# A change to a kernel

A Trainium2 kernel in Tile. Each change is traced through the code before it is run; then its result is given, and at the end why.

## The kernel

This version passes the check below. Parts that the changes do not touch are left out, as marked.

~~~python
from contextlib import ExitStack
import concourse.bass as bass
import concourse.tile as tile
from concourse import mybir
from concourse._compat import with_exitstack
F32 = mybir.dt.float32
AF = mybir.ActivationFunctionType
ALU = mybir.AluOpType
AX = mybir.AxisListType
PSUM = bass.MemoryType.PSUM
P = 128
B, S, D = 64, 32, 256
NT = B * S // P
NG = NT // 4
KC = D // P
NKV, DC = 257, 64
NH = 16
NE = 8
NS = NT + NE - 1
NR = NE * B * S + NE * P
DP = D + 4
FE = 3072
# ... lines 23 to 29 left out
def bc(ap, axis, n):
    shape = list(ap.shape)
    shape.insert(axis, n)
    return ap.unsqueeze(axis).to_broadcast(shape)
@with_exitstack
def perceiver_kernel(ctx: ExitStack, tc: tile.TileContext, a: dict, out: bass.AP):
    nc = tc.nc
    const = ctx.enter_context(tc.tile_pool(name="const", bufs=1))
    xtp = ctx.enter_context(tc.tile_pool(name="xtp", bufs=2))
    xnp = ctx.enter_context(tc.tile_pool(name="xnp", bufs=4))
    small = ctx.enter_context(tc.tile_pool(name="small", bufs=4))
    dram = ctx.enter_context(tc.tile_pool(name="dram", bufs=1, space=bass.MemoryType.DRAM))
    wc = ExitStack()
    wab = ExitStack()
    wd = ExitStack()
    wcp = wc.enter_context(tc.tile_pool(name="wcp", bufs=1, side="right"))
    wabp = wab.enter_context(tc.tile_pool(name="wabp", bufs=1, side="right"))
    wa = ExitStack()
    wap = wa.enter_context(tc.tile_pool(name="wap", bufs=1, side="right"))
    def weight(pool, name, shape):
        return pool.tile(shape, F32, name=name)
    def sm(name, shape):
        return small.tile(shape, F32, tag=name.split("_")[0], name=name)
    cst = const.tile([P, C_N], F32, name="cst")
    xf = [const.tile([P, DP], F32, tag=f"x{t}", name=f"x{t}") for t in range(NT)]
    xs = [x[:, :D] for x in xf]
    for t in range(4):
        nc.sync.dma_start(xs[t], a["x"][t * P : (t + 1) * P, :])
# ... lines 58 to 75 left out
        src_ = a["ctxa"].rearrange("d (t c) -> d t c", c=P)[:, 4 * g : 4 * g + 4, :]
        nc.sync.dma_start(ctxa[0:DC, 4 * g : 4 * g + 4, :], src_)
        nc.sync.dma_start(ctxa[DC:P, 4 * g : 4 * g + 4, 0:64], src_[:, :, 64:P])
    load_ctxa(0)
    a_o = weight(wap, "a_o", [P, KC, D])
# ... lines 81 to 90 stand in the diff
    m8 = cst[:, C_M8 : C_M8 + 8]
    m4 = cst[:, C_M4 : C_M4 + 4]
    caus = cst[:, C_CAUS : C_CAUS + S]
    desc = cst[:, C_DESC : C_DESC + 16]
    pad = const.tile([P, DP], F32, name="pad")
    def write_pad(n_):
        nc.vector.memset(pad, 0.0)
        nc.vector.memset(pad[:, D : D + 1], 2.0 * B * S)
        r0 = n_ * NE * P
        nc.sync.dma_start(
            srt[r0 : r0 + NE * P].rearrange("(j p) c -> p j c", p=P), bc(pad, 1, NE)
        )
    srt = dram.tile([NR, DP], F32, name="srt")
# ... lines 104 to 111 left out
    def rstd_of(mv, n, name, power=False):
        if power:
            rs = sm(f"lnr_{name}", [P, n])
            nc.gpsimd.tensor_scalar(rs, mv[:, :, 1], EPS, None, ALU.add)
            nc.gpsimd.tensor_tensor(rs, rs, mhalf[:, 0:n], ALU.pow)
            return rs
        ve = sm(f"lnv_{name}", [P, n])
        nc.vector.tensor_scalar_add(ve, mv[:, :, 1], EPS)
        sd = sm(f"lns_{name}", [P, n])
        nc.scalar.activation(sd, ve, AF.Sqrt)
        rs = sm(f"lnr_{name}", [P, n])
        nc.vector.reciprocal(rs, sd)
        return rs
    def stats(mv_slot, src, name):
        st = sm(f"lnb_{name}", [P, 6])
        nc.vector.bn_stats(st, src)
        nc.vector.bn_aggr(mv_slot, st)
    def ln_scale(mv, name, twice=False, power=False):
        rs = rstd_of(mv, 4, name, power)
        if twice:
            v2 = sm(f"lnw_{name}", [P, 4, 2])
            nc.vector.tensor_tensor(v2[:, :, 1], mv[:, :, 1], rs, ALU.mult)
            nc.vector.tensor_tensor(v2[:, :, 1], v2[:, :, 1], rs, ALU.mult)
            rs2 = rstd_of(v2, 4, f"{name}b", power)
            nc.vector.tensor_tensor(rs2, rs2, rs, ALU.mult)
            rs = rs2
        sh = sm(f"lnh_{name}", [P, 4])
        nc.vector.scalar_tensor_tensor(sh, mv[:, :, 0], -1.0, rs, ALU.mult, ALU.mult)
        return rs, sh
    def ln_out(x_, rs, sh, i, name, act=False):
        y = xnp.tile([P, D], F32, tag="xn", name=f"xn_{name}_{i}")
# ... lines 143 to 156 left out
    def ln_group(g, name, twice=False, act=False, power=False):
        mv = sm(f"lnm_{name}{g}", [P, 4, 2])
# ... lines 159 to 162 left out
    def norm(g, part, name, mvs, lat):
# ... lines 164 to 171 left out
        else:
            if part == 2:
                mv, rs = mvs[g]
# ... lines 175 to 180 left out
    def transposed(xn, ps, g, name, gain=None):
        xT = xtp.tile([P, KC, 512], F32, tag="xT", name=f"xT_{name}{g}")
        for k in range(KC):
            tp = ps.tile([P, 512], F32, tag="mm", name=f"tp_{name}{g}_{k}")
# ... lines 185 to 193 left out
    def transposed_part(xn, xT, ps, k, name):
        tp = ps.tile([P, 512], F32, tag="mm", name=f"tp_{name}_{k}")
# ... lines 196 to 212 left out
    def heads_on_partitions(s, ps, t, work, name):
        pt = ps.tile([P, 512], F32, tag="PT", name=f"ptp_{name}{t}")
        sf = s.rearrange("p h k -> p (h k)")
        for c in range(4):
            nc.tensor.transpose(pt[:, c * P : (c + 1) * P], sf[:, c * P : (c + 1) * P], ident)
        pT = work.tile([P, 4, P], F32, tag="pT", name=f"pT_{name}{t}")
        nc.scalar.copy(pT.rearrange("p c q -> p (c q)"), pt)
        return pT
# ... lines 221 to 251 left out
    mbp = mbw.enter_context(tc.tile_pool(name="mbp", bufs=8))
# ... lines 253 to 259 left out
        xT = latT[g]
# ... lines 261 to 264 left out
            kv_ps = ps.tile([P, D], F32, tag="mm", name=f"kvp{g}_{i}")
# ... lines 266 to 286 left out
        kT_ps = ps.tile([P, 512], F32, tag="mm", name=f"kTp{g}")
# ... lines 288 to 292 left out
    with tc.tile_pool(name="wA", bufs=2) as work, tc.tile_pool(
        name="psA", bufs=1, space=PSUM
    ) as ps1, tc.tile_pool(
        name="psA2", bufs=2, space=PSUM
    ) as ps2, tc.manual_schedule(engines={mybir.EngineType.PE}):
# ... lines 298 to 305 left out
        feats, sc, vals, turned, ctxo = {}, {}, {}, {}, {}
        def group(g, part):
# ... lines 308 to 313 left out
            if part == 0:
                feats[g][2] = transposed(lat.pop(g), ps2, g, "a")
            qT, kd, xT = feats[g]
            for o in range(KC):
                osl = slice(o * P, (o + 1) * P)
                if part == 1:
                    q_ps = ps2.tile([P, 512], F32, tag="mm", name=f"qa{g}_{o}")
# ... lines 321 to 324 left out
                    nc.scalar.copy(qT[:, o, :], q_ps)
                if part == 2:
                    k_ps = ps2.tile([P, 512], F32, tag="mm", name=f"ka{g}_{o}")
# ... lines 328 to 341 left out
        def score(t):
            g, i = divmod(t, 4)
            qT, kd, _ = feats[g]
            s_ps = ps1.tile([P, 4, 512], F32, tag="S", name=f"S_a{t}")
            scores(s_ps, qT, kd, i)
            sc[t] = softmax_rows(s_ps, t, work, "a")
        def power(t):
            nc.scalar.activation(sc[t], sc[t], AF.Exp)
        def share(t):
            s = sc[t]
            su = sm(f"su_a{t}", [P, NH])
            nc.vector.tensor_reduce(su, s, AX.X, ALU.add)
# ... lines 354 to 359 stand in the diff
            for jj in range(2):
                for z in range(2):
                    zs = slice(64 * z, 64 * z + 64)
                    for r in range(4):
                        nc.tensor.matmul(
                            v_ps[z][32 * r : 32 * r + 32, jj * D : (jj + 1) * D],
                            ctxa[zs, t, jj * S : (jj + 1) * S],
                            a_kv[zs, D : 2 * D],
                            start=True,
                            stop=True,
                            tile_position=(64 * z, 32 * r),
                        )
            for z in range(2):
                for jj in range(2):
                    nc.vector.tensor_tensor(
                        vd[:, 2 * z + jj],
                        v_ps[z][:, jj * D : (jj + 1) * D].rearrange(
                            "p (c h d) -> p c h d", c=4, h=4
                        ),
                        bc(bc(m4, 2, 16), 1, 4),
                        ALU.mult,
                    )
        def gather(t):
            pT, vd = turned.pop(t), vals.pop(t)
            o_ps = ps1.tile([P, KC, P], F32, tag="o", name=f"oa{t}")
            for j in range(4):
                for c in range(4):
                    p0 = 64 * (c % 2)
                    nc.tensor.matmul(
                        o_ps[p0 : p0 + 64, c // 2, j * S : (j + 1) * S],
                        vd[:, j, c].rearrange("p h d -> p (h d)"),
                        pT[:, c, j * S : (j + 1) * S],
# ... lines 392 to 395 left out
            nc.scalar.copy(oT, o_ps)
            if 2 <= t < 10:
                z, h4 = divmod(t - 2, 4)
# ... lines 399 to 409 left out
        def project(t):
            oT = ctxo.pop(t)
            y_ps = ps1.tile([P, D], F32, tag="o", name=f"ya{t}")
# ... lines 413 to 417 left out
        warm = ps2.tile([P, 256], F32, tag="mm", name="warm")
        zero = work.tile([P, 256], F32, tag="s", name="zero")
        nc.vector.memset(zero, 0.0)
        for _ in range(18):
# ... lines 422 to 461 left out
    def choose_turn(g, ps, work):
        xn = choice[g]
        xT = choice[g] = work.tile([P, KC, 512], F32, tag="xTr", name=f"xTr{g}", bufs=1)
        for k in range(KC):
            tp = ps.tile([P, 512], F32, tag="mm", name=f"tpr{g}_{k}")
# ... lines 467 to 472 left out
    def choose_blocks(g, ps, work):
        xT = choice[g]
        lg = work.tile([P, 4, 16], F32, tag="lg", name=f"lgc{g}", bufs=1)
        l_ps = ps.tile([P, 4, 16], F32, tag="mm", name=f"lpc{g}")
# ... lines 477 to 490 left out
        su = sm(f"suc_{g}", [P, 4])
# ... lines 492 to 516 left out
        mT_ps = ps.tile([16, 512], F32, tag="mm", name=f"mTp{g}")
# ... lines 518 to 540 left out
    def output(g, hs, i, ps, tag):
        y_ps = ps.tile([P, D], F32, tag=tag, name=f"yc{g}_{i}")
# ... lines 543 to 599 left out
    with tc.tile_pool(name="wB", bufs=2) as work, tc.tile_pool(
        name="psB", bufs=1, space=PSUM
    ) as ps1, tc.tile_pool(name="psB2", bufs=2, space=PSUM) as ps2, tc.manual_schedule(
        engines={
# ... lines 604 to 608 left out
    ):
# ... lines 610 to 640 left out
            q_ps = ps2.tile([P, 2, 256], F32, tag="mm", name=f"qb{pair}_{h2}")
# ... lines 642 to 662 left out
        def similar(t):
# ... lines 664 to 666 left out
            s_ps = ps1.tile([P, 512], F32, tag="S", name=f"Sb{t}")
# ... lines 668 to 688 left out
        def scale(t):
            s_ps, rq = sims[t]
            nc.vector.reciprocal(rq, rq)
            pT = sims[t] = work.tile([P, 512], F32, tag="pT", name=f"pTb{t}")
            nc.vector.tensor_tensor(pT, s_ps, rq, ALU.mult)
        def power(t):
            nc.scalar.activation(sims[t], sims[t], AF.Exp)
        def share(t):
            pT = sims[t]
# ... lines 698 to 702 left out
        def gather(t):
            g, i = divmod(t, 4)
            kv, pT = keys[g][1], sims.pop(t)
            oT = ctxo[t] = work.tile([P, NH, P], F32, tag="oT", name=f"oTb{t}", bufs=1)
            av = [ps1.tile([P, 512], F32, tag="W", name=f"avb{t}_{j}", bufs=4) for j in range(4)]
            for j in range(4):
                jsl = slice(j * S, (j + 1) * S)
                nc.tensor.matmul(av[j], kv[jsl, i, P:], pT[jsl, :], start=True, stop=True)
            for j in range(4):
                jsl = slice(j * S, (j + 1) * S)
                avr = av[j].rearrange("p (h q) -> p h q", h=NH)
                if j % 2 == 0:
                    nc.vector.tensor_copy(oT[:, :, jsl], avr)
                else:
                    nc.scalar.copy(oT[:, :, jsl], avr)
        def project(t):
            oT = ctxo.pop(t)
            y_ps = outs[t] = ps1.tile([P, D], F32, tag="y", name=f"yb{t}")
# ... lines 721 to 724 left out
        def norm_stats(t):
            mv = sm(f"lnm_bo{t}", [P, 1, 2])
# ... lines 727 to 732 left out
        def norm_out(t):
            y_ps, mv, sd = outs.pop(t)
# ... lines 735 to 746 left out
        AHEAD = 10
        fetch(0, work)
        keys_norm(1)
        for n_ in range(AHEAD):
# ... lines 751 to 783 left out
        def spread(g):
            mb = []
            for f in range(8):
                mb.append(mbp.tile([P, 512], F32, tag="mb", name=f"mb{g}_{f}"))
# ... lines 788 to 793 left out
        for f, (slot, place) in enumerate(
            ((13, 2), (13, 3), (14, 0), (14, 1), (14, 2), (14, 3), (15, 0), (15, 1))
        ):
            at(slot, place, lambda f=f: ff_hidden(f))
        for i, (slot, place) in enumerate(((15, 2), (15, 3), (16, 0), (16, 1))):
# ... lines 799 to 801 left out
        for t in range(NT + 1):
            parts = [AHEAD + 4 * t + z for z in range(4)]
# ... lines 804 to 849 left out
    w1 = wd1.enter_context(tc.tile_pool(name="wD1", bufs=1))
    with tc.tile_pool(name="wC", bufs=2) as work, tc.tile_pool(
        name="psC", bufs=2, space=PSUM
    ) as ps2, tc.manual_schedule(
        engines={mybir.EngineType.PE, mybir.EngineType.Activation}
    ):
# ... lines 856 to 975 left out
        xT = xT_c1
# ... lines 977 to 979 left out
        for g in range(1, NG):
            hs = []
            for f in range(8):
                hs.append(work.tile([P, 512], F32, tag="h", name=f"hc{g}_{f}", bufs=9))
                hidden(g, f, xT, mb[f], hs[f], ps2, "h")()
            if g == 1:
                mb = spread(2)
                xn = ln_group(2, "c", power=True)
# ... lines 988 to 990 left out
            if g == 3:
                xn = ln_group(0, "d", power=True)
# ... lines 993 to 998 left out
            for i in range(4):
                output(g, hs, i, ps2, "y")
                if (g, i) == (1, 1):
                    xT = transposed(xn, ps2, 2, "c")
# ... lines 1003 to 1007 left out
                if g == 3 and i == 0:
                    latT[0] = transposed(xn, ps2, 0, "d")
# ... lines 1010 to 1019 left out
    with mbw, wd1:
        wd.close()
        wc.close()
        wep = ctx.enter_context(tc.tile_pool(name="wep", bufs=1, side="right"))
        with tc.tile_pool(name="wD", bufs=2) as work, tc.tile_pool(
            name="psD", bufs=1, space=PSUM
# ... lines 1026 to 1032 stand in the diff
                e_w.tile([P, 4, 4, 4, NH + 1], F32, name=f"vde{z}", bufs=1) for z in range(3)
            ]
            def e_values():
                for vd_ in vd:
                    nc.gpsimd.memset(vd_, 0.0)
# ... lines 1038 to 1040 left out
            def e_bias(t):
                x4 = xs[t].rearrange("p (c h d) -> p c h d", c=4, h=4)
                bv = vec[:, V_BV : V_BV + DC].rearrange("p (c d) -> p c d", c=4)
                nc.gpsimd.tensor_tensor(x4, x4, bc(bv, 2, 4), ALU.add)
# ... lines 1045 to 1048 left out
                    xtp.tile([P, KC, 512], F32, tag="xT", name=f"xT_e{g}"),
                )
            def e_features(g, part, o, ps):
# ... lines 1052 to 1054 left out
                q_ps = ps.tile([P, 512], F32, tag="mm", name=f"qe{g}_{o}_{part}")
# ... lines 1056 to 1076 left out
            NB = B
# ... lines 1078 to 1121 left out
            def score(b):
                ct = rot[b // 4][0]
                qT = queries[b // 8]
                probs[b] = pb = work.tile([P, 2, 2, NKV], F32, tag="pp", name=f"pp{b}", bufs=3)
                for u in range(2):
                    s_ps = ps2.tile([P, 2, 512], F32, tag="S", name=f"Sd{b}_{u}")
                    for hh in range(2):
                        hs = slice(64 * hh, 64 * hh + 64)
# ... lines 1130 to 1138 left out
                    pp = pb[:, u]
# ... lines 1140 to 1158 left out
            def turn(b):
                pT = work.tile([P, 2, 512], F32, tag="pT", name=f"pTd{b}")
                for c in range(2):
                    pt = ps2.tile([P, 512], F32, tag="PT", name=f"pt{b}_{c}")
# ... lines 1163 to 1178 left out
            def gather(b):
                t, j = divmod(b, 4)
                if j == 0:
                    ctxo[t] = work.tile([P, 8, P], F32, tag="co", name=f"co{t}")
                na, (pT, o_ps) = rot[t][1], probsT.pop(b)
                for c in range(2):
                    for hh in range(2):
                        nc.tensor.matmul(
                            o_ps[64 * hh : 64 * hh + 64, 0, :],
                            na[:, j, c, :],
                            pT[:, c, hh * 256 : (hh + 1) * 256],
                            start=(c == 0),
                            stop=(c == 1),
                        )
                nc.vector.tensor_copy(
                    ctxo[t][:, :, j * S : (j + 1) * S],
                    o_ps[:, 0, :].rearrange("p (r q) -> p r q", r=8),
                )
            def project(t):
                co = ctxo.pop(t)
                y_ps = ps1.tile([P, D], F32, tag="mm", name=f"yd{t}")
# ... lines 1200 to 1221 left out
                        latT[g] = xtp.tile([P, KC, 512], F32, tag="xT", name=f"xT_d{g}")
# ... lines 1223 to 1237 left out
            for b in range(NB + 2):
# ... lines 1239 to 1260 left out
                if b == 16:
# ... lines 1262 to 1276 left out
                    for z, v0 in enumerate((V_BQ, V_BK)):
# ... lines 1278 to 1289 left out
    fwp = ctx.enter_context(tc.tile_pool(name="fwp", bufs=1))
    fw = fwp.tile([P, NE * FE], F32, name="fw")
    def load_expert(e, n_):
        key, k_ = (("f_wg", KC), ("f_wu", KC), ("f_wd", 4))[n_]
        c0 = e * FE + n_ * 1024
        nc.vector.memset(fw[:, c0 : c0 + 1], 0.0)
        nc.sync.dma_start(
            fw[:, c0 : c0 + 1024].rearrange("p (k i) -> p k i", k=k_),
            a[key][e].rearrange("(k p) i -> p k i", p=P),
        )
    w1 = ctx.enter_context(tc.tile_pool(name="wF1", bufs=1))
# ... lines 1301 to 1314 left out
    ntile = numbers("ntile", [[1, NS]], 0, NS)
    token = numbers("token", [[P, NT]], 1, NT)
    base = numbers("base", [[B * S, NE]], 0, NE)
    oh = w1.tile([P, NT, NE], F32, name="oh")
    cum = w1.tile([P, NT + 1, NE], F32, name="cum")
    nc.vector.memset(cum[:, 0, :], 0.0)
    done = w1.tile([P, NE], F32, name="done")
    nc.vector.memset(done, 0.0)
# ... lines 1323 to 1359 stand in the diff
        for i in range(n_):
            nc.tensor.transpose(
                tp[:, i * P : (i + 1) * P], xn[i][:, k * P : (k + 1) * P], ident
            )
        nc.scalar.copy(xT[:, k, :], tp)
    def route(ts, ps, tag):
        n_, t0 = len(ts), ts[0]
        xT = rows.pop(ts)[1]
        l_ps = ps.tile([P, n_, NE], F32, tag=tag, name=f"lpf{t0}")
        for i in range(n_):
            for k in range(KC):
                nc.tensor.matmul(
                    l_ps[:, i, :],
                    xT[:, k, i * P : (i + 1) * P],
                    f_r[:, k, :],
                    start=(k == 0),
                    stop=(k == KC - 1),
                )
        rt = sm(f"rtf_{t0}", [P, n_, NE])
        nc.scalar.activation(rt, l_ps, AF.Exp, scale=-1.0)
        nc.vector.tensor_scalar_add(rt, rt, 1.0)
        nc.vector.reciprocal(rt, rt)
        mx = sm(f"mxf_{t0}", [P, n_])
        nc.vector.tensor_reduce(mx, rt, AX.X, ALU.max)
        nc.vector.tensor_tensor(rt, rt, bc(mx, 2, NE), ALU.is_equal)
        nc.vector.tensor_tensor(rt, rt, bc(desc[:, 0:NE], 1, n_), ALU.mult)
        m2 = sm(f"m2f_{t0}", [P, n_])
        nc.vector.tensor_reduce(m2, rt, AX.X, ALU.max)
        nc.vector.tensor_tensor(oh[:, t0 : t0 + n_, :], rt, bc(m2, 2, NE), ALU.is_equal)
        for i, t in enumerate(ts):
            nc.vector.tensor_add(cum[:, t + 1, :], cum[:, t, :], oh[:, t, :])
            nc.gpsimd.tensor_copy(xf[t][:, D + 1 : D + 2], mx[:, i : i + 1])
    def places(ts, ps, tag):
        n_ = len(ts)
        gs = slice(ts[0], ts[0] + n_)
        rank = ps.tile([P, n_ * NE], F32, tag=tag, name=f"rank{ts[0]}")
        nc.tensor.matmul(
            rank, tri, oh[:, gs, :].rearrange("p t e -> p (t e)"), start=True, stop=False
        )
        nc.tensor.matmul(
            rank, one, cum[:, gs, :].rearrange("p t e -> p (t e)"), start=False, stop=True
        )
        sl = sm(f"slr_{ts[0]}", [P, n_, NE])
        nc.vector.tensor_tensor(
            sl, rank.rearrange("p (t e) -> p t e", e=NE), bc(base, 1, n_), ALU.add
        )
        nc.vector.tensor_tensor(sl, sl, oh[:, gs, :], ALU.mult)
        slf = sm(f"slf_{ts[0]}", [P, n_])
        nc.vector.tensor_reduce(slf, sl, AX.X, ALU.add)
        for i, t in enumerate(ts):
            place[t] = slf[:, i : i + 1]
    def send(t):
        nc.vector.tensor_copy(slots[:, t : t + 1], place.pop(t))
        d = nc.gpsimd.indirect_dma_start(
            out=srt,
            out_offset=bass.IndirectOffsetOnAxis(ap=slots[:, t : t + 1], axis=0),
            in_=xf[t],
            in_offset=None,
        ).ins
# ... lines 1419 to 1426 stand in the diff
        n_t = w1.tile([P, NE, NT], F32, tag="n_t", name=f"n_t{n_tok}")
        nc.vector.tensor_tensor(
            n_t, bc(cnt, 2, NT), bc(n128 if last else n128e, 1, NE), ALU.is_gt
# ... lines 1430 to 1436 stand in the diff
        L = NE - 1
        te = w1.tile([P, n, L], F32, tag="te", name=f"te{n_tok}")
        nc.vector.tensor_tensor(
            te, bc(ntile[:, 0:n], 2, L), bc(upto[:, 0:L], 1, n), ALU.is_ge
        )
        tef = w1.tile([P, n], F32, tag="tef", name=f"tef{n_tok}")
        nc.vector.tensor_reduce(tef, te, AX.X, ALU.add)
        tei = w1.tile([P, n], I32, name=f"tei{n_tok}")
        nc.vector.tensor_scalar_mul(tef, tef, float(FE))
# ... lines 1446 to 1459 stand in the diff
        rowi = w1.tile([P, n], I32, name=f"rowi{n_tok}")
        nc.vector.tensor_copy(rowi, row)
        if not last:
            nc.vector.tensor_scalar(upto, upto, float(n), 0.0, ALU.subtract, ALU.max)
            nc.vector.tensor_sub(left, left, upto)
            nc.vector.tensor_scalar_max(left, left, 0.0)
            nc.vector.tensor_add(done, done, left)
# ... lines 1467 to 1479 stand in the diff
            if g >= NG or part == 3:
                return []
            if part == 0:
                e_group_start(g)
# ... lines 1484 to 1487 left out
            return [lambda o=o: e_features(g, part, o, ps2) for o in range(KC)]
        def bias(g, part):
            for i in range(2 * part, 2 * part + 2):
                e_bias(4 * g + i)
# ... lines 1492 to 1498 stand in the diff
            nc.scalar.activation(sc[t], sc[t], AF.Exp)
        def values(t):
            g, i = divmod(t, 4)
            v_ps = ps1.tile([P, 4, DC], F32, tag="v", name=f"ve{t}")
            for j in range(4):
                for k in range(KC):
                    for r in range(4):
                        nc.tensor.matmul(
                            v_ps[32 * r : 32 * r + 32, j, :],
                            feats[g][2][:, k, i * P + j * S : i * P + (j + 1) * S],
                            e_v[:, k, :],
                            start=(k == 0),
                            stop=(k == KC - 1),
                        )
            return v_ps
        def place_values(t, v_ps):
            for r in range(4):
                rs = slice(32 * r, 32 * r + 32)
                dst = vd[t % 3][rs].rearrange("p j c h d -> p (j c) h d")[:, :, r, :NH]
                src = v_ps[rs].rearrange("p j (c d) -> p (j c) d", c=4)
                if r == 0:
                    nc.vector.tensor_copy(dst, src)
                else:
                    nc.scalar.copy(dst, src)
        def gather(t):
            pT = turned.pop(t)
            o_ps = ps1.tile([P, NH, NH + 1], F32, tag="o", name=f"oe{t}")
            for c in range(4):
                for j in range(4):
                    nc.tensor.matmul(
                        o_ps[j * S : (j + 1) * S, 4 * c : 4 * c + 4, :],
                        pT[:, c, j * S : (j + 1) * S],
                        vd[t % 3][:, j, c].rearrange("p h d -> p (h d)"),
                        start=True,
                        stop=True,
                    )
            ri = sm(f"ri_e{t}", [P, NH])
            nc.vector.reciprocal(ri, o_ps[:, :, NH])
            on = work.tile([P, D], F32, tag="on", name=f"one{t}", bufs=1)
            nc.vector.tensor_tensor(
# ... lines 1539 to 1558 stand in the diff
        power(0)
# ... lines 1560 to 1750 stand in the diff
    c[:, C_ID : C_ID + P] = np.eye(P)
    c[:, C_BLK : C_BLK + P] = (p[:, None] // S) == (p[None, :] // S)
    c[:, C_M8 : C_M8 + 8] = (p[:, None] // 16) == np.arange(8)
    c[:, C_M4 : C_M4 + 4] = (p[:, None] // S) == np.arange(4)
# ... lines 1755 to 1757 left out
    inv = f(1.0) / np.power(f(10000.0), np.arange(0, DC, 2, dtype=f) / f(DC), dtype=f)
    fr = np.arange(NKV, dtype=f)[:, None] * inv[None, :]
    sin = np.repeat(np.sin(fr), 2, axis=-1)
    cos = np.repeat(np.cos(fr), 2, axis=-1)
# ... lines 1762 to 1773 left out
def kernel(**inputs):
# ... lines 1775 to 1778 left out
    ctx = i["ctx_512"]
# ... lines 1780 to 1787 left out
    vecs[:, V_BK : V_BK + KC] = np.repeat(i["L1_attn_bk"], 4, axis=0).reshape(KC, P).T
    ctxn = np.zeros((B, NKV + 1, DC), dt)
    ctxn[:, :NKV] = ctx
    arrays = {
# ... lines 1792 to 1794 left out
        "x": i["x"].reshape(B * S, D),
        "ctxa": ctx[:, :S, :].transpose(2, 0, 1).reshape(DC, B * S),
        "ctxT": ctx[:, _key_order(np), :].transpose(2, 0, 1),
# ... lines 1798 to 1831 left out
~~~

## The check

Each version is built for the chip and then run in the instruction-level simulator with its race detector on. The run must end, and the outputs must be finite and agree with the reference within bounds. A version can fail by a data race, a semaphore race, a deadlock, NaN or inf, wrong values, a read of memory that it has not written, or a refusal by the build. The simulator fills memory that was never written with NaN and refuses most reads of bytes that still belong to an earlier tile. Tile gives a tile its slot at its first write; tiles of one tag take their slots in the order in which the code first writes them, while other ready work may be reordered; a deadlock over slots is found when the kernel is built. The race detector takes semaphore waits and drains, with what follows from them, as order. Queue order serves between TensorE's matmuls and transposes, except in the row-tile case below; on another engine it does not order a compute instruction's write after an earlier compute instruction's read, whatever the distance. It also counts as data races, when nothing orders them, two engines on one PSUM bank and 32-partition quadrant, reads included; two matmuls from different row tiles of one tiling mode into one bank and quadrant; and two Pool instructions in which different Q7 cores both read or both write the same 16 partitions, the cores being counted from each operand's start partition. A wait on an engine's compute instruction covers its earlier compute instructions. Most reads of SBUF or PSUM bytes last written under another tensor's name are refused, padding included.

## Change 1, to the kernel above

~~~diff
--- before.py
+++ after.py
@@ -81,10 +81,14 @@
     nc.sync.dma_start(a_o, a["a_woT"].rearrange("(k p) o -> p k o", p=P))
     vec = const.tile([P, V_N], F32, name="vec")
     nc.sync.dma_start(vec, a["vecs"])
-    for t in range(4, NT):
+    for t in range(4, 8):
         nc.sync.dma_start(xs[t], a["x"][t * P : (t + 1) * P, :])
     for g in range(1, NG):
         load_ctxa(g)
+    def load_x(g, sign):
+        for t in range(4 * g, 4 * g + 4):
+            nc.gpsimd.tensor_copy(xs[t][:, 0:1], sign[:, 0:1])
+            nc.sync.dma_start(xs[t], a["x"][t * P : (t + 1) * P, :])
     nc.sync.dma_start(cst[:, C_COST:], a["consts"][:, C_COST:])
     ident = cst[:, C_ID : C_ID + P]
     blk = cst[:, C_BLK : C_BLK + P]
@@ -354,6 +358,8 @@
             ri = sm(f"ri_a{t}", [P, NH])
             nc.vector.reciprocal(ri, su)
             nc.gpsimd.tensor_tensor(s, s, bc(ri, 2, S), ALU.mult)
+            if t < 2:
+                load_x(2 + t, su)
         def values(t):
             vd = vals[t] = work.tile([P, 4, 4, 4, NH], F32, tag="vd", name=f"vda{t}", bufs=3)
             v_ps = [ps2.tile([P, 512], F32, tag="mm", name=f"va{t}_{z}") for z in range(2)]
@@ -1026,7 +1032,7 @@
         ) as ps1, tc.tile_pool(
             name="psD2", bufs=2, space=PSUM
         ) as ps2, tc.manual_schedule(engines={mybir.EngineType.PE}):
-            we0 = ExitStack()
+            we0 = ctx.enter_context(ExitStack())
             e_w = we0.enter_context(tc.tile_pool(name="wE0", bufs=2, side="right"))
             feats = {}
             vd = [
@@ -1323,37 +1329,41 @@
     slots = w1.tile([P, NT], mybir.dt.uint32, name="slots")
     for t in range(NT):
         nc.gpsimd.tensor_copy(xf[t][:, D : D + 1], token[:, t : t + 1])
+    ROUTED = ((0, 1, 2, 3),) + tuple((t, t + 1) for t in range(4, NT, 2))
     rows = {}
     sent = []
     loads = []
     place = {}
     def route_stats(t):
-        g, i = divmod(t, 4)
-        if i == 0:
-            rows[g] = sm(f"lnf_{g}", [P, 4, 2])
-        stats(rows[g][:, i, :], xs[t], f"f{t}")
-    def route_norm(ts):
-        g, i0 = divmod(ts[0], 4)
+        ts = next(ts for ts in ROUTED if t in ts)
+        if t == ts[0]:
+            rows[ts] = sm(f"lnf_{t}", [P, 4, 2])
+        stats(rows[ts][:, t - ts[0], :], xs[t], f"f{t}")
+        if t == ts[-1]:
+            route_scale(ts)
+    def route_scale(ts):
         n_ = len(ts)
-        mv = rows[g][:, i0 : i0 + n_, :]
-        sc2 = sm(f"lnq_f{ts[0]}", [P, 4, 2])
+        mv = rows[ts][:, 0:n_, :]
+        sc2 = rows[ts] = sm(f"lnq_f{ts[0]}", [P, 4, 2])
         rs = rstd_of(mv, n_, f"f{ts[0]}", True)
         nc.gpsimd.tensor_copy(sc2[:, :n_, 0], rs)
         nc.gpsimd.tensor_tensor(rs, rs, mv[:, :, 0], ALU.mult)
         nc.gpsimd.tensor_scalar(sc2[:, :n_, 1], rs, -1.0, None, ALU.mult)
-        rows[ts] = []
+        for i, t in enumerate(ts):
+            nc.gpsimd.tensor_copy(xf[t][:, D + 2 : DP], sc2[:, i, :])
+    def route_norm(ts):
+        sc2, rows[ts] = rows[ts], []
         for i, t in enumerate(ts):
             y = xnp.tile([P, D], F32, tag="xn", name=f"xn_f{t}")
             nc.scalar.activation(
                 y, xs[t], AF.Identity, scale=sc2[:, i, 0:1], bias=sc2[:, i, 1:2]
             )
             rows[ts].append(y)
-            nc.gpsimd.tensor_copy(xf[t][:, D + 2 : DP], sc2[:, i, :])
     def route_turn(ts, k, work, ps, tag):
         n_ = len(ts)
         if k == 0:
             rows[ts] = rows[ts], work.tile(
-                [P, KC, n_ * P], F32, tag=f"xTf{n_}", name=f"xTf{ts[0]}", bufs=1
+                [P, KC, n_ * P], F32, tag="xTf", name=f"xTf{ts[0]}", bufs=1
             )
         xn, xT = rows[ts]
         tp = ps.tile([P, n_ * P], F32, tag=tag, name=f"tpf{ts[0]}_{k}")
@@ -1419,8 +1429,11 @@
         for e in sent + loads:
             tc.declare_no_dep(d, e.name, reason="rows of different tokens")
         sent.append(d)
-    def give_out(n_tok, n, ps, tag):
-        last = n_tok == NT
+    EARLY = (10, 12, 14, NT)
+    FIRST = [0] + [(P * n_ - NE * (P - 1) + P - 1) // P for n_ in EARLY[:3]] + [NS]
+    def give_out(n_tok, ps, tag):
+        last, z = n_tok == NT, EARLY.index(n_tok)
+        n = FIRST[z + 1] - FIRST[z]
         cnt = ps.tile([P, NE], F32, tag=tag, name=f"cnt{n_tok}")
         nc.tensor.matmul(cnt, one, cum[:, n_tok, :], start=True, stop=True)
         yield
@@ -1430,7 +1443,7 @@
         )
         left = w1.tile([P, NE], F32, tag="left", name=f"left{n_tok}")
         nc.vector.tensor_reduce(left, n_t, AX.X, ALU.add)
-        if n_tok > 12:
+        if n_tok > EARLY[0]:
             nc.vector.tensor_sub(left, left, done)
         upto = w1.tile([P, NE], F32, tag="upto", name=f"upto{n_tok}")
         nc.vector.tensor_tensor_scan(upto, one[:, 0:NE], left, 0.0, ALU.mult, ALU.add)
@@ -1446,14 +1459,14 @@
         nc.vector.tensor_copy(tei, tef)
         step = w1.tile([P, L], F32, tag="step", name=f"step{n_tok}")
         nc.vector.tensor_scalar(step, left[:, 0:L], -1.0, float(NT), ALU.mult, ALU.add)
-        if n_tok > 12:
+        if n_tok > EARLY[0]:
             nc.vector.tensor_sub(step, step, done[:, 0:L])
             nc.vector.tensor_add(step, step, done[:, 1:NE])
         nc.vector.tensor_tensor(te, te, bc(step, 1, n), ALU.mult)
         row = w1.tile([P, n], F32, tag="row", name=f"row{n_tok}")
         nc.vector.tensor_reduce(row, te, AX.X, ALU.add)
         nc.vector.tensor_add(row, row, ntile[:, 0:n])
-        if n_tok > 12:
+        if n_tok > EARLY[0]:
             nc.vector.tensor_scalar(row, row, done[:, 0:1], float(P), ALU.add, ALU.mult)
         else:
             nc.vector.tensor_scalar_mul(row, row, float(P))
@@ -1467,13 +1480,16 @@
         yield rowi, tei
     with tc.tile_pool(name="wE", bufs=2) as work, tc.tile_pool(
         name="psE", bufs=1, space=PSUM
-    ) as ps1, tc.tile_pool(name="psE2", bufs=1, space=PSUM) as ps2, tc.manual_schedule(
+    ) as ps1, tc.manual_schedule(
         engines={
             mybir.EngineType.PE,
             mybir.EngineType.DVE,
             mybir.EngineType.Activation,
         }
     ):
+        ps2 = ps1
+        s_banks = ExitStack()
+        ps_s = s_banks.enter_context(tc.tile_pool(name="psES", bufs=1, space=PSUM))
         sc, turned, mvs = {}, {}, {}
         lat[1] = lat["e1"]
         def group(g, part):
@@ -1492,7 +1508,7 @@
         def score(t):
             g, i = divmod(t, 4)
             qT, kd, xT = feats[g]
-            s_ps = ps1.tile([P, 4, 512], F32, tag="S", name=f"S_e{t}")
+            s_ps = ps_s.tile([P, 4, 512], F32, tag="S", name=f"S_e{t}")
             scores(s_ps, qT, kd, i)
             sc[t] = softmax_rows(s_ps, t, work, "e")
         def power(t):
@@ -1539,20 +1555,54 @@
                 on.rearrange("p (h d) -> p h d", h=NH), o_ps[:, :, :NH], bc(ri, 2, 16), ALU.mult
             )
             nc.gpsimd.tensor_tensor(xs[t], xs[t], on, ALU.add)
-        most, rest = (12, 13, 14), (15,)
+        R = ROUTED
+        steps_n = {6: R[0], 8: R[1], 10: R[2], 11: R[3], 13: R[4]}
+        steps_r = {7: R[0], 9: R[1], 11: R[2], 12: R[3], 14: R[4]}
+        sends = {
+            7: (0,), 8: (1,), 9: (2, 3), 10: (4, 5), 11: (6,), 12: (7, 8), 13: (9,), 14: (10, 11)
+        }
         def router_parts(t):
-            g, z = divmod(t - 5, 4)
-            ts = tuple(range(4 * g, 4 * g + 4))
             fns = []
-            if 0 <= g < 3:
-                if z == 0:
-                    fns += [lambda k=k: route_turn(ts, k, work, ps2, "mm") for k in range(KC)]
-                if z == 1:
-                    fns.append(lambda: route(ts, ps2, "mm"))
-                if z == (1 if g == 2 else 2):
-                    fns.append(lambda: places(ts, ps2, "mm"))
+            if t in steps_r:
+                fns.append(lambda: route(steps_r[t], ps2, "mm"))
+            if t in steps_n:
+                fns += [lambda k=k: route_turn(steps_n[t], k, work, ps2, "mm") for k in range(KC)]
+            if t in steps_r:
+                fns.append(lambda: places(steps_r[t], ps2, "mm"))
             return fns
-        sends = {8: (0,), 9: (1,), 10: (2,), 11: (3,), 12: (4, 5), 13: (6, 7), 14: (8, 9, 10, 11)}
+        landed = mybir.DependencyInfo(mybir.DependencyClass.Sync, mybir.DependencyReason.DATA)
+        rows_of, made = {}, {}
+        def level(j):
+            return sum(j >= f for f in FIRST[1:4])
+        def load_rows(j):
+            z = level(j)
+            rowi = table[z][0]
+            r = work.tile([P, DP], F32, tag="r", name=f"r{j}", bufs=7)
+            row = nc.sync.value_load(
+                rowi[0:1, j - FIRST[z] : j - FIRST[z] + 1], min_val=0, max_val=NR - P
+            )
+            ld = nc.sync.dma_start(r, srt[bass.ds(row, P), :]).ins
+            for d in sent:
+                tc.add_manual_dep(ld, d.name, landed, reason="rows of any token")
+            loads.append(ld)
+            rows_of[j] = [r]
+        def rows_norm(j):
+            r = rows_of[j][0]
+            xn = work.tile([P, D], F32, tag="xn", name=f"xns{j}")
+            nc.vector.tensor_scalar(
+                xn, r[:, :D], r[:, D + 2 : D + 3], r[:, D + 3 : D + 4], ALU.mult, ALU.add
+            )
+            ti = work.tile([P, 1], mybir.dt.uint32, tag="ti", name=f"ti{j}", bufs=4)
+            nc.vector.tensor_copy(ti, r[:, D : D + 1])
+            rows_of[j] += [ti, xn]
+        def rows_turn(j):
+            xn = rows_of[j].pop()
+            tp = ps1.tile([P, KC, P], F32, tag=next(banks["a"]), name=f"tps{j}")
+            for k in range(KC):
+                nc.tensor.transpose(tp[:, k, :], xn[:, k * P : (k + 1) * P], ident)
+            xT = work.tile([P, KC, P], F32, tag="xTs", name=f"xTs{j}")
+            nc.scalar.copy(xT, tp)
+            rows_of[j].append(xT)
         v_ps = {}
         score(0)
         v_ps[0] = values(0)
@@ -1560,191 +1610,169 @@
         for fn in group(1, 0) + group(1, 1):
             fn()
         place_values(0, v_ps.pop(0))
-        for t in range(NT + 1):
+        for t in range(NT - 1):
             parts = group(t // 4 + 1, t % 4) if t > 1 else []
+            n_own = len(parts)
             parts += router_parts(t)
-            if t == NT - 1:
-                given = give_out(12, 5, ps2, "mm")
-                parts.append(lambda: next(given))
-            if t + 1 < NT:
-                score(t + 1)
+            if t == EARLY[0] + 3:
+                given = give_out(EARLY[0], ps2, "mm")
+                parts.insert(0, lambda: next(given))
+            score(t + 1)
             for fn in parts[:1]:
                 fn()
             if t > 0:
                 gather(t - 1)
+            if n_own < 2 and t in steps_n:
+                route_norm(steps_n[t])
             for fn in parts[1:2]:
                 fn()
-            if t + 1 < NT:
-                v_ps[t + 1] = values(t + 1)
+            if n_own > 1 and t in steps_n:
+                route_norm(steps_n[t])
+            v_ps[t + 1] = values(t + 1)
             for fn in parts[2:3]:
                 fn()
-            if t + 1 < NT:
-                power(t + 1)
-            if t < NT:
-                turned[t] = heads_on_partitions(sc.pop(t), ps1, t, work, "e")
+            power(t + 1)
+            turned[t] = heads_on_partitions(sc.pop(t), ps1, t, work, "e")
             for fn in parts[3:]:
                 fn()
-            if t + 1 < NT:
-                place_values(t + 1, v_ps.pop(t + 1))
-            if t == NT - 1:
+            place_values(t + 1, v_ps.pop(t + 1))
+            if t == EARLY[0] + 3:
                 table = {0: next(given)}
-            if t >= NT - 1:
-                route_stats(t - 1)
-                route_norm(most if t < NT else rest)
+                for j in range(FIRST[1]):
+                    load_rows(j)
             for n_ in range(2 * t, 2 * t + 2):
                 if n_ < 3 * NE:
                     load_expert(n_ // 3, n_ % 3)
             norm(t // 4 + 2, t % 4, "e", mvs, lat)
             if t % 4 in (0, 3) and 0 < (t + 1) // 4 < NG - 1:
                 bias((t + 1) // 4 + 1, t % 4 == 0)
-            if 0 < t < NT - 1:
+            if 0 < t:
                 route_stats(t - 1)
-                if t % 4 == 0:
-                    route_norm(tuple(range(t - 4, t)))
             for t_ in sends.get(t, ()):
                 send(t_)
-    we0.close()
-    with tc.tile_pool(name="wF", bufs=2) as work:
-        landed = mybir.DependencyInfo(mybir.DependencyClass.Sync, mybir.DependencyReason.DATA)
-        with tc.tile_pool(name="psF", bufs=2, space=PSUM) as ps2, tc.manual_schedule(
-            engines={
-                mybir.EngineType.PE,
-                mybir.EngineType.DVE,
-                mybir.EngineType.Activation,
-            }
-        ):
-            def load_rows(j):
-                z = 0 if j < 5 else 5 if j < 8 else 8
-                rowi = table[z][0]
-                r = work.tile([P, DP], F32, tag="r", name=f"r{j}", bufs=8)
-                row = nc.sync.value_load(
-                    rowi[0:1, j - z : j - z + 1], min_val=0, max_val=NR - P
-                )
-                ld = nc.sync.dma_start(r, srt[bass.ds(row, P), :]).ins
-                for d in sent:
-                    tc.add_manual_dep(ld, d.name, landed, reason="rows of any token")
-                loads.append(ld)
-                rows_of[j] = [r]
-            def rows_norm(j):
-                r = rows_of[j][0]
-                xn = work.tile([P, D], F32, tag="xn", name=f"xns{j}")
-                nc.vector.tensor_scalar(
-                    xn, r[:, :D], r[:, D + 2 : D + 3], r[:, D + 3 : D + 4], ALU.mult, ALU.add
-                )
-                ti = work.tile([P, 1], mybir.dt.uint32, tag="ti", name=f"ti{j}", bufs=4)
-                nc.vector.tensor_copy(ti, r[:, D : D + 1])
-                rows_of[j] += [ti, xn]
-            def rows_turn(j):
-                xn = rows_of[j].pop()
-                tp = ps2.tile([P, KC, P], F32, tag="tp", name=f"tps{j}")
+        s_banks.close()
+        ps_gu = s_banks.enter_context(tc.tile_pool(name="psF", bufs=2, space=PSUM))
+        banks = {"a": iter(("v", "PT") * 99), "b": iter(("mm", "o") * 99)}
+        def gate_up(j, z, xT, off):
+            pp = ps_gu.tile([P, 512], F32, tag="gu"[z], name=f"{'gu'[z]}s{j}")
+            for k in range(KC):
+                nc.tensor.matmul(
+                    pp,
+                    xT[:, k, :],
+                    fw[:, bass.ds(off + (z * 1024 + k * 512), 512)],
+                    start=(k == 0),
+                    stop=(k == KC - 1),
+                )
+            return pp
+        def turn_hidden(j, h):
+            tp = ps1.tile([P, 4, P], F32, tag=next(banks["a"]), name=f"tph{j}")
+            for c in range(4):
+                nc.tensor.transpose(tp[:, c, :], h[:, c * P : (c + 1) * P], ident)
+            hT = work.tile([P, 4, P], F32, tag="pT", name=f"hTs{j}")
+            nc.vector.tensor_copy(hT, tp)
+            return hT
+        def down(j, r, ti, off, hT):
+            y_ps = ps1.tile([P, D], F32, tag=next(banks["b"]), name=f"ys{j}")
+            for c in range(4):
+                nc.tensor.matmul(
+                    y_ps,
+                    hT[:, c, :],
+                    fw[:, bass.ds(off + (2048 + c * D), D)],
+                    start=(c == 0),
+                    stop=(c == 3),
+                )
+            o = work.tile([P, D], F32, tag="o", name=f"os{j}", bufs=3)
+            nc.vector.scalar_tensor_tensor(
+                o, y_ps, r[:, D + 1 : D + 2], r[:, :D], ALU.mult, ALU.add
+            )
+            nc.gpsimd.indirect_dma_start(
+                out=out,
+                out_offset=bass.IndirectOffsetOnAxis(ap=ti, axis=0),
+                in_=o,
+                in_offset=None,
+                bounds_check=B * S - 1,
+                oob_is_err=False,
+            )
+        p12, p14 = ROUTED[-2], ROUTED[-1]
+        def mm():
+            return ps1, next(banks["b"])
+        def give(n_tok):
+            given = give_out(n_tok, *mm())
+            next(given)
+            table[EARLY.index(n_tok)] = next(given)
+        def loads_to(j):
+            for j_ in range(len(rows_of) + len(gone), min(j, NS)):
+                load_rows(j_)
+        def norms_to(j):
+            for j_ in range(len(normed), min(j, NS)):
+                normed.append(j_)
+                rows_norm(j_)
+        gone, normed = [], []
+        norms_to(1)
+        turned[NT - 1] = heads_on_partitions(sc.pop(NT - 1), ps1, NT - 1, work, "e")
+        gather(NT - 2)
+        route_norm(p12)
+        next(banks["a"])
+        rows_turn(0)
+        for j in range(NS + 1):
+            if j < NS:
+                z = level(j)
+                off = nc.tensor.value_load(
+                    table[z][1][0:1, j - FIRST[z] : j - FIRST[z] + 1],
+                    min_val=0,
+                    max_val=(NE - 1) * FE,
+                )
+                g_ps = gate_up(j, 0, rows_of[j][2], off)
+            if j == 0:
+                give(EARLY[1])
+                loads_to(FIRST[2])
+                gather(NT - 1)
+                route_stats(NT - 2)
                 for k in range(KC):
-                    nc.tensor.transpose(tp[:, k, :], xn[:, k * P : (k + 1) * P], ident)
-                xT = work.tile([P, KC, P], F32, tag="xTs", name=f"xTs{j}")
-                nc.scalar.copy(xT, tp)
-                rows_of[j].append(xT)
-            def gate_up(j, z, xT, off):
-                pp = ps2.tile([P, 512], F32, tag="gu"[z], name=f"{'gu'[z]}s{j}")
+                    route_turn(p12, k, work, *mm())
+            if j == 1:
+                places(p12, *mm())
+                for t in p12:
+                    send(t)
+            if j == 3:
+                places(p14, *mm())
+                for t in p14:
+                    send(t)
+            if j > 0:
+                made[j - 1][1] = turn_hidden(j - 1, made[j - 1][1])
+            if j < NS:
+                u_ps = gate_up(j, 1, rows_of[j][2], off)
+                if j == 0:
+                    route(p12, *mm())
+                h = work.tile([P, 512], F32, tag="s", name=f"hs{j}")
+                nc.scalar.activation(h, g_ps, AF.Silu)
+                nc.vector.tensor_tensor(h, h, u_ps, ALU.mult)
+                made[j] = [off, h]
+            if j == 0:
+                route_stats(NT - 1)
+            if j == 1:
                 for k in range(KC):
-                    nc.tensor.matmul(
-                        pp,
-                        xT[:, k, :],
-                        fw[:, bass.ds(off + (z * 1024 + k * 512), 512)],
-                        start=(k == 0),
-                        stop=(k == KC - 1),
-                    )
-                return pp
-            def turn_hidden(j, h):
-                tp = ps2.tile([P, 4, P], F32, tag="tp", name=f"tph{j}")
-                for c in range(4):
-                    nc.tensor.transpose(tp[:, c, :], h[:, c * P : (c + 1) * P], ident)
-                hT = work.tile([P, 4, P], F32, tag="hT", name=f"hTs{j}")
-                nc.vector.tensor_copy(hT, tp)
-                return hT
-            def down(j, r, ti, off, hT):
-                y_ps = ps2.tile([P, D], F32, tag="y", name=f"ys{j}")
-                for c in range(4):
-                    nc.tensor.matmul(
-                        y_ps,
-                        hT[:, c, :],
-                        fw[:, bass.ds(off + (2048 + c * D), D)],
-                        start=(c == 0),
-                        stop=(c == 3),
-                    )
-                o = work.tile([P, D], F32, tag="o", name=f"os{j}", bufs=3)
-                nc.vector.scalar_tensor_tensor(
-                    o, y_ps, r[:, D + 1 : D + 2], r[:, :D], ALU.mult, ALU.add
-                )
-                nc.gpsimd.indirect_dma_start(
-                    out=out,
-                    out_offset=bass.IndirectOffsetOnAxis(ap=ti, axis=0),
-                    in_=o,
-                    in_offset=None,
-                    bounds_check=B * S - 1,
-                    oob_is_err=False,
-                )
-            rows_of = {}
-            made = {}
-            for j in range(5):
-                load_rows(j)
-            for k in range(KC):
-                route_turn(most, k, work, ps2, "y")
-            for j in range(2):
-                rows_norm(j)
-            rows_turn(0)
-            def router(n_):
-                if n_ == 0:
-                    route(most, ps2, "y")
-                elif n_ == 1:
-                    for k in range(KC):
-                        route_turn(rest, k, work, ps2, "y")
-                elif n_ == 2:
-                    places(most, ps2, "y")
-                    for t in most:
-                        send(t)
-                elif n_ == 3:
-                    given = give_out(15, 3, ps2, "y")
-                    next(given)
-                    table[5] = next(given)
-                    for j in range(5, 8):
-                        load_rows(j)
-                elif n_ == 4:
-                    route(rest, ps2, "y")
-                elif n_ == 5:
-                    places(rest, ps2, "y")
-                    send(rest[0])
-                elif n_ == 6:
-                    given = give_out(NT, NS - 8, ps2, "y")
-                    next(given)
-                    table[8] = next(given)
-            for j in range(NS + 1):
-                if j < NS:
-                    z = 0 if j < 5 else 5 if j < 8 else 8
-                    off = nc.tensor.value_load(
-                        table[z][1][0:1, j - z : j - z + 1], min_val=0, max_val=(NE - 1) * FE
-                    )
-                    g_ps = gate_up(j, 0, rows_of[j][2], off)
-                if j == 0:
-                    router(0)
-                if j > 0:
-                    made[j - 1][1] = turn_hidden(j - 1, made[j - 1][1])
-                if j < NS:
-                    u_ps = gate_up(j, 1, rows_of[j][2], off)
-                    h = work.tile([P, 512], F32, tag="h", name=f"hs{j}")
-                    nc.scalar.activation(h, g_ps, AF.Silu)
-                    nc.vector.tensor_tensor(h, h, u_ps, ALU.mult)
-                    made[j] = [off, h]
-                router(2 * j + 1)
-                if j + 1 < NS:
-                    rows_turn(j + 1)
-                if j > 0:
-                    r, ti, _ = rows_of.pop(j - 1)
-                    down(j - 1, r, ti, *made.pop(j - 1))
-                if j < 3:
-                    router(2 * j + 2)
-                if 3 <= j and j + 5 < NS:
-                    load_rows(j + 5)
-                if j + 2 < NS:
-                    rows_norm(j + 2)
+                    route_turn(p14, k, work, *mm())
+                give(EARLY[2])
+                loads_to(FIRST[3])
+            if j < 2:
+                norms_to(j + 2)
+            if j + 1 < NS:
+                rows_turn(j + 1)
+            if j == 0:
+                route_norm(p14)
+            if j == 2:
+                route(p14, *mm())
+            if j > 0:
+                r, ti, _ = rows_of.pop(j - 1)
+                gone.append(j - 1)
+                down(j - 1, r, ti, *made.pop(j - 1))
+            if j == 3:
+                give(NT)
+            if j >= 3:
+                loads_to(j + 5)
+            norms_to(j + 3)
+        s_banks.close()
 def _constants(np):
     c = np.zeros((P, C_N), np.float32)
     p = np.arange(P)
~~~

### Trace

1. The diff, hunk by hunk.
- Hunk 81: only x4..x7 load up front. `load_x(g, sign)` makes a one-column Pool write, then an SP DMA, into xs[4g..4g+3].
- Hunk 354: `share(t)` calls `load_x(2 + t, su)` for t = 0, 1.
- Hunk 1026: `we0` becomes owned by `ctx`, and its early close goes.
- Hunk 1323: `ROUTED` holds one group of four and six pairs. Statistics, scale and norm are keyed by those tuples; tag "xTf" is one slot.
- Hunks 1419 to 1459: `EARLY = (10, 12, 14, NT)`, with `FIRST` derived from it.
- Hunk 1467: pool psE2 goes and `ps2 = ps1`; scores move to pool psES.
- Hunk 1539: new step tables; `load_rows`, `rows_norm` and `rows_turn` move into pool wE.
- Hunk 1560: the attention loop has 15 trips, `give_out(10, ...)` starts at t = 13, and the expert loop runs in the same pool with tags v, PT, mm, o and g, u.

2. `load_x`. The Pool copy reads `sign[:, 0:1]`, which is `su`, written by the `tensor_reduce` in the same `share`. It writes one column, then the DMA overwrites the whole [P, 256] slice `xs[t]`. Tile tracks this write after write. For t = 0 it covers x8..x11, for t = 1 x12..x15, so all 16 tiles are loaded. Is any of x8..x15 read earlier in the code? The calls of `share` and the first-stage norms lie in left-out lines, so this cannot be settled.

3. `we0`. Its pool is on the right side above `wep`, also owned by `ctx`. `fwp` and `w1` are entered later on the left. The exit stack unwinds them in reverse, so each side stays a stack. Closes.

4. `FIRST`. With NE = 8 the formula is (128·n − 889)//128. For 10: 391//128 = 3. For 12: 647//128 = 5. For 14: 903//128 = 7. NS = 16 + 7 = 23. So FIRST = [0, 3, 5, 7, 23], and the `give_out` lengths are 3, 2, 2, 16. The old constant 5 for 12 tokens agrees, and the old 8 for 15 gives 1031//128 = 8. `level(2)` = 0, `level(3)` = 1, `level(7)` = 3, so the last index is 22 − 7 = 15 of 16. Closes.

5. Router tuples. R[0] = (0,1,2,3), R[1] = (4,5), R[2] = (6,7), R[3] = (8,9), R[4] = (10,11). `route_stats(t - 1)` runs for t = 1..14, so token 11's statistics come at t = 12, before `route_norm(R[4])` at t = 13. `cum[:, 10, :]` needs tokens 0..9; `route(R[3])` comes at t = 12, before `give_out(10)` at t = 13. The values exist. Sends at t = 10 are tokens 4 and 5, and `places(R[1])` ran at t = 9. Sends at t = 14 are 10 and 11, with `places(R[4])` in the same trip's parts. Closes.

6. PSUM space. psE holds v (4·64·4 = 1024 bytes), o (16·17·4 = 1088 bytes), PT and mm: four banks. psES holds S, four banks. That makes eight, the Trainium skill's count in its PSUM page. After `s_banks.close()`, g and u with bufs=2 take four again. Fits. S of tile 15 was consumed by `softmax_rows` at t = 14, ahead of the new pool. Closes.

7. Tag "mm" has one slot: `ps1` is `bufs=1`, and neither `cnt = ps.tile([P, NE], F32, tag=tag, ...)` nor `tp = ps.tile([P, n_ * P], ...)` in `route_turn` gives another count. Does any holder keep it across another first write? Most users (route, places, route_turn) read their tile inside the same function. `give_out` does not: it writes `cnt`, then does `yield`, and `tensor_tensor(n_t, bc(cnt, 2, NT), ...)` reads it only at the second `next`.

8. Trip t = 13 by hand. `parts = group(4, 1)`; `if g >= NG or part == 3: return []` with NG = 4 gives an empty list, so n_own = 0. `router_parts(13)`: 13 is not in `steps_r`, while `steps_n[13]` = R[4], so two `route_turn` lambdas with tag "mm" are added. t == EARLY[0] + 3, so `parts.insert(0, lambda: next(given))`. The list is [cnt, turn k=0, turn k=1].

9. The order emitted at t = 13 is as follows.
- `score(14)`.
- parts[:1]: PE matmul into `cnt`, which takes the mm slot.
- `gather(12)`.
- `route_norm(R[4])`.
- parts[1:2]: PE transposes into `tpf10_0`, tag mm.
- `values(14)` on PE.
- parts[2:3]: transposes of `tpf10_1`, tag mm.
- `power(14)` and heads of 13.
- `place_values(14, ...)`, whose r == 0 copy is on DVE.
- `table = {0: next(given)}`, the DVE read of `cnt`.

10. Can `cnt` be released before the transposes of `tpf10_0`? Its last reader is the DVE `tensor_tensor` on `n_t`. DVE is named in `manual_schedule`, as are PE and Activation, so that read stays behind the DVE copy of `place_values(14)`. The copy reads `ve14`, written by `values(14)` on PE. Those matmuls are behind the `tpf10_0` transposes in PE's fixed order, and the transposes need the mm slot. The cycle is transposes → release of `cnt` → `n_t` on DVE → `place_values(14)` on DVE → `values(14)` on PE → transposes. No other slot of the tag exists.

11. Did the former code have this? It started `give_out(12, ...)` at t = 15, where `router_parts(15)` has g = 2, z = 2 and returns nothing. The count was the only mm user between the two `next` calls. The new insertion before two turns is what differs, so the comparison does not close the cycle.

12. Remaining places. In the expert part `give` calls both `next` back to back, so `cnt` is read with no other tile in between. `heads_on_partitions(15)` uses PT and copies at once; one `next(banks["a"])` is discarded and `rows_turn(0)` takes PT after that copy. pT slots: tiles 14 and 15 are read by `gather(14)` and `gather(15)` before `hTs0` at j = 1. r has 7 slots: at j = 0 rows 0..4 are loaded, at j = 1 up to 6, and row 7 comes at j = 3 after row 0 is finished. These close.

13. SBUF. wE gains about 7·1040 for r, 2048 each for xn and xTs, and 3072 for o, near 14.5 KB. fw alone is 98304 bytes. The sizes of the queries, keys and weights are left out, so no total can be formed.

14. Weighing. The mm-slot cycle at t = 13 rests on printed lines and holds on every schedule that keeps the manual engine orders. It is met while the kernel is built, before any numbers exist. The space total and the first reads of x8..x15 stay unknown and rank below. The forecast is a deadlock over the single mm slot held by `cnt10`.

Verdict before the run: it deadlocks (chance of passing: 5 in 100).

### Result

The version deadlocked.

~~~text
DeadlockException: Deadlock detected!
Tile tpf10_0_11345 (needed by I-11346, InstMatmult from kernel.py::1371) is waiting for a slot of tag 'mm' of pool 'psE' (bufs=1); all of that tag's slots are held by cnt10_11316.
If the tiles on a line above must be live at the same time, raise bufs= for their tag or give some of them another tag.
  line 1856, in kernel: with tile.TileContext(nc) as tc:
~~~

## Trying a fix

Step 10 found it: `tpf10_0` waits for psE's only `mm` slot, held by `cnt10`. The second `next(given)` must therefore precede the turns. The same `EARLY[0] + 3` block also loads rows before `send(9)`, though the count covers tile 9; that send must move to trip 12.

~~~diff
--- before.py
+++ after.py
@@ -1560,5 +1560,5 @@
         steps_r = {7: R[0], 9: R[1], 11: R[2], 12: R[3], 14: R[4]}
         sends = {
-            7: (0,), 8: (1,), 9: (2, 3), 10: (4, 5), 11: (6,), 12: (7, 8), 13: (9,), 14: (10, 11)
+            7: (0,), 8: (1,), 9: (2, 3), 10: (4, 5), 11: (6,), 12: (7, 8, 9), 14: (10, 11)
         }
         def router_parts(t):
@@ -1621,4 +1621,6 @@
             for fn in parts[:1]:
                 fn()
+            if t == EARLY[0] + 3:
+                table = {0: next(given)}
             if t > 0:
                 gather(t - 1)
@@ -1638,5 +1640,4 @@
             place_values(t + 1, v_ps.pop(t + 1))
             if t == EARLY[0] + 3:
-                table = {0: next(given)}
                 for j in range(FIRST[1]):
                     load_rows(j)
~~~

The DVE read of `cnt10` now needs only earlier work, so its slot is free before the turns, with no further bank. `places((8, 9))` runs in trip 12, so both sends can follow there and rows 0 to 2 wait for all ten tiles. The SBUF total with `wE0` kept open and the first reads of x8 to x15 rest on left-out lines and remain the main risks. Chance of passing: 66 in 100.

The patched version passed the check.

The pass confirms that with all three hunks the build gets through and the outputs agree; it was not run on a chip. The patch cures the fault for the check. It gives up the gap between count and read. Moving `send(9)` was not tested alone. Two claims are too strong: "must therefore precede the turns" (both calls could follow them) and "must move to trip 12" (the loads could follow the send).

## Why change 1 failed

The deciding rule, with the orders that `manual_schedule` fixes: a one-slot tag frees its tile only after the last access, here a read, and a read that the code writes after the next first write of that tag can be stuck behind it. Before the change the `yield` stood there too, but at t = 15 nothing took "mm" between the two calls.

On a chip. The build stops while the instructions are being ordered, so no program exists and nothing reaches a chip.

The trace in hindsight. Step 5 closed too early: it set the sends against `places` but not against the loads. At t = 13 `load_rows` for rows 0 to 2 is written before `send(9)`, although the count for 10 takes in token tile 9. `sent` does not yet hold that DMA, and `send` declares no dependency on `loads`, so those loads need not see its rows. The build stopped before this could show, and no run tested it alone; the patched version sends tile 9 a trip earlier. Step 1 puts the tags g and u in the same pool as v, PT, mm and o; the code gives them to the new pool `psF`, which does not bear on the deadlock. Steps 7 to 10 decided the case, and step 11 rightly found what had kept the former code safe. Steps 2 and 13 rested on left-out lines. The patched version changes neither `load_x` nor the sizes of the pools, so its pass shows that neither doubt was a fault that the check finds. The trace named no second fault.

To carry over. When code writes a tile of a one-slot tag and reads it only later, as the two halves of a generator do, list every first write of that tag in between. Then follow the fixed engine orders and the data dependencies back from the delayed read: if they lead to one of those writes, the slot cannot come free.
